# A change to a kernel

A Trainium2 kernel in raw Bass. Each change is traced through the code before it is run; then its result is given, and at the end why.

## The inputs

From the reference program:

~~~python
kernel_name = 'mk_macaron_d2_jaxref_r8_6e575e'
~~~

The reference program's inputs, by name, type and shape:

~~~text
L0_attn_x: float32 [1, 2048, 128]
L0_attn_Wq: float32 [256, 128]
L0_attn_Wkv_down: float32 [64, 128]
L0_attn_Wk_up: float32 [256, 64]
L0_attn_Wv_up: float32 [256, 64]
L0_attn_Wo: float32 [128, 256]
L0_ffn_Wr: float32 [128, 8]
L0_ffn_br: float32 [8]
L0_ffn_W1: float32 [8, 128, 512]
L0_ffn_b1: float32 [8, 512]
L0_ffn_W2: float32 [8, 512, 256]
L0_ffn_b2: float32 [8, 256]
L0_ffn_W3: float32 [8, 256, 128]
L0_ffn_b3: float32 [8, 128]
L1_attn_Wqkv: float32 [128, 384]
L1_attn_Wo: float32 [128, 128]
L1_ffn_router_w: float32 [32, 128]
L1_ffn_router_bias: float32 [32]
L1_ffn_gate_w: float32 [32, 128, 128]
L1_ffn_up_w: float32 [32, 128, 128]
L1_ffn_down_w: float32 [32, 128, 128]
L1_ffn_sgate_w: float32 [512, 128]
L1_ffn_sup_w: float32 [512, 128]
L1_ffn_sdown_w: float32 [128, 512]
~~~

## The kernel

This version passes the check below. Parts that the changes do not touch are left out, as marked.

~~~python
import numpy as np
import concourse.bass as bass
from concourse import mybir
# ... lines 4 to 9 stand in the diff
ACT = mybir.ActivationFunctionType
AX = mybir.AxisListType
P = 128
N = 2048
D = 128
NT = N // P
BANK = 512
NC4 = N // BANK
EPS = 1e-5
class Scope:
    used = []
    def __init__(self, nc, ctx, prefix):
        self.nc, self.ctx, self.prefix = nc, ctx, prefix
    def sb(self, name, shape, dt=F32):
        return self.ctx.enter_context(self.nc.sbuf_tensor(f"{self.prefix}_{name}", shape, dt))
    def ps(self, name, shape, dt=F32):
        return self.ctx.enter_context(self.nc.psum_tensor(f"{self.prefix}_{name}", shape, dt))
    def sem(self, name):
        s = self.nc.alloc_semaphore(f"{self.prefix}_{name}")
        Scope.used.append(s)
        return s
def clear_semaphores(nc):
    nc.clear_and_free_semaphores(Scope.used)
    nc.all_engine_barrier()
    Scope.used = []
class Arrivals:
# ... lines 36 to 43 left out
    def wait(self, engine, *names):
        for name in names:
            if name in self.sems:
                engine.wait_ge(self.sems[name], self.counts[name])
def layernorm_phase(nc, prefix, x_sb, xn, xnT, ident, sync_program=None):
    with ExitStack() as ctx:
        sc = Scope(nc, ctx, prefix)
# ... lines 51 to 65 left out
        block = ctx.enter_context(nc.Block())
        if sync_program:
            @block.sync
            def _(sp):
                sync_program(sp)
        @block.vector
        def _(dve):
# ... lines 73 to 81 left out
            for t in range(NT):
                dve.tensor_scalar(xn[:, t, :], x_sb[:, t, :], meanvar[:, t, 0:1], rstd[:, t:t + 1],
                                  ALU.subtract, ALU.mult).then_inc(xn_done, 1)
        @block.scalar
        def _(act):
            act.wait_ge(eps_set, 1)
            act.activation(warm[:, :], eps[:, :], ACT.Sqrt)
            act.wait_ge(var_done, NT)
            act.activation(std[:, :], meanvar[:, :, 1], ACT.Sqrt, bias=eps[:, 0:1]).then_inc(std_done, 1)
            for c in range(NC4):
                act.wait_ge(tp_done, 4 * (c + 1))
                act.copy(xnT[:, c * BANK:(c + 1) * BANK], tp[:, c, :]).then_inc(copied, 1)
            act.wait_ge(copied, NC4)
        @block.tensor
        def _(pe):
            for t in range(NT):
                pe.wait_ge(xn_done, t + 1)
                pe.transpose(tp[:, t // 4, (t % 4) * P:(t % 4 + 1) * P], xn[:, t, :], ident[:, :]).then_inc(tp_done, 1)
class AttnShape:
    def __init__(self, heads, hd, units):
        self.H, self.HD = heads, hd
        self.R = heads * hd
        self.RH = self.R // P
        self.U = units
        self.G = NC4 // units
        self.W = P // self.G
# ... lines 108 to 119 stand in the diff
    AHEAD = 12
# ... lines 121 to 142 stand in the diff
        mstack_in = [sc.sem(f"mstack_in{i}") for i in range(2)]
        sstack_in = [sc.sem(f"sstack_in{i}") for i in range(2)]
        maxrow_out = sc.sem("maxrow_out")
        maxrow_in = [sc.sem(f"maxrow_in{i}") for i in range(2)]
        v_in = sc.sem("v_in")
        m_done = sc.sem("m_done")
        m_used = sc.sem("m_used")
        s_done = sc.sem("s_done")
        exp_done = sc.sem("exp_done")
        pv_done = sc.sem("pv_done")
        o_copied = sc.sem("o_copied")
        parts_done = sc.sem("parts_done")
        split_step = sc.sem("split_step")
        own_step = sc.sem("own_step")
        norm_step = sc.sem("norm_step")
        block = ctx.enter_context(nc.Block())
# ... lines 159 to 183 left out
        def slot(h, par, idx):
# ... lines 185 to 193 left out
        def run_rounds(eng, one):
            with eng.Fori(0, H // 2 - 1) as i:
                for par in range(2):
                    one(i * 2 + par, par, "loop", lambda ahead, par=par: i + (par + ahead) // 2 + 1)
            for h, kind in ((H - 2, "second last"), (H - 1, "last")):
# ... lines 199 to 234 stand in the diff
                if kind != "last":
                    load_max_rows(h + 1, 1 - par)
            run_rounds(sp, one)
# ... lines 238 to 244 stand in the diff
                pool.memset(vh[i][:, :, HD:HD + 1], 1.0).then_inc(ones_set, 1)
                pool.wait_ge(ones_set, i + 1)
            def copy_v(h, par):
                pool.tensor_copy(vh[par][:, :, 0:HD], v_all[:, :, bass.ds(h * HD, HD)]).then_inc(v_in, 1)
# ... lines 249 to 256 left out
        def _(pe):
            def turn(number, slot, kind, what, h, par, loads):
                pe.wait_ge(m_used, number + 1)
                if kind == "m":
# ... lines 261 to 278 stand in the diff
                    for c in range(4):
                        last = pe.transpose(ps_m[:, slot, c * P:(c + 1) * P], src[:, c * P:(c + 1) * P], ident[:, :])
                    last.then_inc(m_done, 1)
            def score_chunk(h, par, q):
                s, g = q // G, q % G
# ... lines 284 to 294 stand in the diff
                if kt == 0:
                    pe.wait_ge(o_copied, h * U + (s // NT + 1))
                if s == 0:
                    pe.wait_ge(v_in, h + 1)
                for g in range(G):
                    last = pe.matmul(ps_o[g * W:(g + 1) * W, :], vh[par][:, kt, :], probs[:, (s * G + g) % SLOTS, :],
                                     start=(kt == 0), stop=(kt == NT - 1))
# ... lines 302 to 308 stand in the diff
                    score_chunk(h, par, s * G + g)
                    if between:
# ... lines 311 to 347 left out
        def _(act):
            act.sem_inc(exp_done, SBANKS)
            act.sem_inc(o_copied, 1)
            def exps(h, s):
                for q in range(s * G, (s + 1) * G):
                    act.wait_ge(s_done, h * CH + (q + 1))
# ... lines 354 to 360 stand in the diff
            def one(h, par, kind, loads):
                for s in range(1, STEPS):
# ... lines 363 to 365 left out
                if kind != "last":
                    exps(h + 1, 0)
                copy_out(h, par, U - 1)
            exps(0, 0)
# ... lines 370 to 383 stand in the diff
                dve.reduce_max(half_max[:, of, c // 2, c % 2:c % 2 + 1], ps_m[:, slot, :], AX.X).then_inc(m_used, 1)
            def split_max(number, of, h):
                dve.wait_ge(m_used, number + 3)
# ... lines 387 to 401 stand in the diff
                src = ps_m[:, slot, 0:BANK].rearrange("p (c g w) -> p g c w", c=4, g=G)
                dve.reciprocal(rsum[:, :, :], src[:, :, :, HD]).then_inc(norm_step, 1)
                dve.wait_ge(norm_step, h * U + (unit + 1))
# ... lines 405 to 409 left out
                last.then_inc(m_used, 1)
# ... lines 411 to 420 left out
            def one(h, par, kind, loads):
                base = turn_base(h)
                for idx, (_, k, what) in enumerate(rounds[kind]):
                    if k == "m":
                        ahead, c = what
                        read_max(base + idx, slot(h, par, idx), (par + ahead) % 2, c)
                        if c == MCH - 1:
                            split_max(base + idx, (par + ahead) % 2, h + ahead)
                    elif k == "t":
                        read_rows(base + idx, slot(h, par, idx), h + 1)
                    else:
# ... lines 432 to 453 stand in the diff
        block = ctx.enter_context(nc.Block())
        @block.tensor
        def _(pe):
            for c in range(NC4):
                if c >= 2:
                    pe.wait_ge(lat_copied, c - 1)
                pe.matmul(ps_lat[:, c % 2, :], w["kv_down"][:, :], xnT[:, c * BANK:(c + 1) * BANK],
# ... lines 461 to 467 stand in the diff
                                     start=True, stop=True)
                else:
                    pe.wait_ge(lat_copied, c + 1)
                    last = pe.matmul(ps[:, u % RING, :], w["k_up"][:, cols], latT[:, c * BANK:(c + 1) * BANK],
                                     start=True, stop=True)
                last.then_inc(proj_done, 1)
# ... lines 474 to 481 left out
        @block.scalar
        def _(act):
# ... lines 484 to 498 stand in the diff
                   .then_inc(v_copied, 1)
# ... lines 500 to 517 stand in the diff
                sp.wait_ge(low_done, u + 1)
                dst = (parts_q, parts_k)[which]
                sp.dma_start(dst[:, half * P:(half + 1) * P, c * BANK:(c + 1) * BANK].rearrange("a r n -> r a n"),
# ... lines 521 to 537 stand in the diff
        proj_done = sc.sem("proj_done")
# ... lines 539 to 546 stand in the diff
        block = ctx.enter_context(nc.Block())
        @block.tensor
        def _(pe):
            for u, (which, c) in enumerate(units):
# ... lines 551 to 555 left out
                last.then_inc(proj_done, 1)
# ... lines 557 to 561 left out
        def _(dve):
            dve.wait_ge(table_in, 32)
            for u in range(U + 2):
                if u < U:
                    which, c = units[u]
                    i, cols = u % RING, slice(c * BANK, (c + 1) * BANK)
                    dve.wait_ge(proj_done, u + 1)
                    if u >= RING:
                        dve.wait_ge(low_done, u - RING + 1)
# ... lines 571 to 604 stand in the diff
            act.wait_ge(v_copied, NC4)
        @block.sync
        def _(sp):
            sp.dma_start(cos[:, :], cos_dram).then_inc(table_in, 16)
            sp.dma_start(sin[:, :], sin_dram).then_inc(table_in, 16)
            for u, (which, c) in enumerate(units):
                sp.wait_ge(low_done, u + 1)
                dst = (parts_q, parts_k)[which]
                sp.dma_start(dst[:, :, c * BANK:(c + 1) * BANK].rearrange("a r n -> r a n"),
                             part[u % RING][:, :, :]).then_inc(part_out[u % RING], 16)
            for i in range(RING):
                sp.wait_ge(part_out[i], 16 * len([u for u in range(U) if u % RING == i]))
def attn_out_phase(nc, prefix, sh, attn_tok, w_o, x_sb, ident):
    with ExitStack() as ctx:
        sc = Scope(nc, ctx, prefix)
# ... lines 620 to 624 left out
        block = ctx.enter_context(nc.Block())
# ... lines 626 to 647 left out
        def _(act):
            for c in range(NC4):
                act.wait_ge(tp_done, c + 1)
                if c >= 2:
                    act.wait_ge(y_done, c - 1)
                act.copy(attT[c % 2][:, :, :], ps_t[:, c % 2, :, :]).then_inc(t_copied, 1)
        @block.vector
        def _(dve):
            for c in range(NC4):
                dve.wait_ge(y_done, c + 1)
                xs = x_sb[:, 4 * c:4 * c + 4, :].rearrange("p t d -> p (t d)")
                dve.tensor_tensor(xs, xs, ps_y[:, c % 2, :], ALU.add).then_inc(x_done, 1)
            dve.wait_ge(x_done, NC4)
class MoeShape:
    def __init__(self, name, experts, top, hidden):
        self.name, self.E, self.K, self.F = name, experts, top, hidden
        most = (N * top + experts * (P - 1)) // P
        self.TILES = -(-most // 4) * 4
def routing_phase(nc, prefix, ms, xnT, w_r, bias, softmax, place, weight, expert_row, ident, before, ones_bf,
                  arrivals):
    E, K, TILES = ms.E, ms.K, ms.TILES
    with ExitStack() as ctx:
        sc = Scope(nc, ctx, prefix)
# ... lines 671 to 683 left out
        count = sc.sb("count", [P, E, NT])
# ... lines 685 to 701 left out
        exp_done, shifted = sc.sem("exp_done"), sc.sem("shifted")
# ... lines 703 to 705 left out
        block = ctx.enter_context(nc.Block())
        per_token = lambda a: a.unsqueeze(2).to_broadcast([P, NT, E])
        @block.sync
        def _(sp):
            arrivals.wait(sp, f"{ms.name}_zeros", f"{ms.name}_shared")
        @block.gpsimd
        def _(pool):
            pool.iota(iota_e[:, :, :], pattern=[[0, NT], [1, E]], base=0, channel_multiplier=0,
                      allow_small_or_imprecise_dtypes=True)
            pool.iota(iota_p[:, :], pattern=[[0, 1]], base=0, channel_multiplier=1,
                      allow_small_or_imprecise_dtypes=True)
            pool.memset(ones_e[:, :], 1.0)
            pool.memset(first[:, :, :], 1.0).then_inc(consts, 1)
            pool.wait_ge(consts, 1)
            pool.memset(first[:, :, 0:1], 0.0).then_inc(consts, 1)
        @block.tensor
        def _(pe):
# ... lines 723 to 731 left out
            pe.matmul(ps_e[:, :], of_tile[:, :], ident[:, :], start=True, stop=True).then_inc(row_done, 1)
        if softmax:
            @block.scalar
            def _(act):
                act.wait_ge(shifted, 1)
                act.activation(score[:, :, :], logits[:, :, :], ACT.Exp).then_inc(exp_done, 1)
        @block.vector
        def _(dve):
            steps = [0]
            def then(ins):
                steps[0] += 1
                ins.then_inc(chain, 1)
                dve.wait_ge(chain, steps[0])
# ... lines 745 to 748 left out
            if softmax:
                then(dve.tensor_reduce(stat[:, :], logits[:, :, :], AX.X, ALU.max))
                dve.tensor_tensor(logits[:, :, :], logits[:, :, :], per_token(stat[:, :]), ALU.subtract).then_inc(shifted, 1)
                dve.wait_ge(exp_done, 1)
# ... lines 753 to 772 left out
            total = onehot[:, 0, :, :]
            if K == 1:
                dve.tensor_copy(taken[:, :, :], total).then_inc(taken_done, 1)
            else:
                then(dve.tensor_tensor(picked[:, 0, :, :], onehot[:, 0, :, :], onehot[:, 1, :, :], ALU.add))
                then(dve.tensor_tensor(picked[:, 1, :, :], onehot[:, 2, :, :], onehot[:, 3, :, :], ALU.add))
                dve.tensor_tensor(taken[:, :, :], picked[:, 0, :, :], picked[:, 1, :, :], ALU.add).then_inc(taken_done, 1)
# ... lines 780 to 803 left out
def dispatch_phase(nc, prefix, ms, xn, xnT, place, x_dram, shared, x_sb, arrivals):
    K = ms.K
    with ExitStack() as ctx:
        sc = Scope(nc, ctx, prefix)
# ... lines 808 to 820 left out
        block = ctx.enter_context(nc.Block())
        @block.sync
        def _(sp):
            arrivals.wait(sp, f"{ms.name}_experts")
        @block.gpsimd
        def _(pool):
            for t in range(NT):
                for k in range(K):
                    pool.indirect_dma_start(x_dram, bass.IndirectOffsetOnAxis(ap=place[:, k, t:t + 1], axis=0),
                                            xn[:, t, :], None).then_inc(rows_out, 16)
            pool.wait_ge(rows_out, 16 * NT * K)
# ... lines 832 to 857 left out
        def _(act):
            for n in range(NC4 * FS):
                act.wait_ge(gu_done, n + 1)
                if n >= 2:
                    act.wait_ge(hid_done, n - 1)
                act.activation(act_gate[n % 2][:, :], ps_g[:, n % 2, :], ACT.Silu).then_inc(silu_done, 1)
        @block.vector
        def _(dve):
            def add(c):
# ... lines 867 to 880 left out
def combine_phase(nc, prefix, ms, place, weight, y_dram, x_sb):
    K, RING = ms.K, 16
    with ExitStack() as ctx:
        sc = Scope(nc, ctx, prefix)
# ... lines 885 to 887 left out
        block = ctx.enter_context(nc.Block())
        @block.gpsimd
        def _(pool):
            for n in range(NT * K):
                t, k = n // K, n % K
                if n >= RING:
                    pool.wait_ge(added, n - RING + 1)
                pool.indirect_dma_start(got[:, n % RING, :], None, y_dram,
                                        bass.IndirectOffsetOnAxis(ap=place[:, k, t:t + 1], axis=0))\
                    .then_inc(row_in[n % RING], 16)
        @block.vector
        def _(dve):
            for n in range(NT * K):
                t, k = n // K, n % K
                dve.wait_ge(row_in[n % RING], 16 * (n // RING + 1))
                if k:
                    dve.wait_ge(added, n)
                w = weight[:, t, k:k + 1] if K > 1 else 0.5
                dve.scalar_tensor_tensor(x_sb[:, t, :], got[:, n % RING, :], w, x_sb[:, t, :], ALU.mult, ALU.add)\
                   .then_inc(added, 1)
            dve.wait_ge(added, NT * K)
def load_experts(eng, nc, expert_row, first, count):
    _, values = nc.values_load_multi_w_load_instructions(
        expert_row[0:1, bass.ds(first, count)], [eng.engine],
        skip_runtime_bounds_check_because="routing clamps every tile's expert to 0 .. E - 1")
    return values
def swiglu_experts_phase(nc, prefix, ms, w, expert_row, x_dram, y_dram, ident):
    GROUPS = ms.TILES // 4
    SIZE = 3 * P
    with ExitStack() as ctx:
        sc = Scope(nc, ctx, prefix)
# ... lines 919 to 938 left out
        block = ctx.enter_context(nc.Block())
        x_g = x_dram.rearrange("(g i p) d -> g p i d", i=4, p=P)
        y_g = y_dram.rearrange("(g i p) d -> g p i d", i=4, p=P)
        def run_bodies(eng, one, after=0):
# ... lines 943 to 952 left out
        def _(sp):
            def load(g, par):
                sp.dma_start(x_in[par][:, :, :], x_g[bass.ds(g, 1), :, :, :].rearrange("o p i d -> (o p) i d"))\
                  .then_inc(loaded[par], 16)
# ... lines 957 to 1067 left out
def gelu_experts_phase(nc, prefix, ms, w, expert_row, x_dram, y_dram, ident):
# ... lines 1069 to 1071 left out
    with ExitStack() as ctx:
        sc = Scope(nc, ctx, prefix)
# ... lines 1074 to 1082 left out
        ones = sc.sb("ones", [1, P])
# ... lines 1084 to 1094 left out
        block = ctx.enter_context(nc.Block())
        x_t = x_dram.rearrange("(t p) d -> t p d", p=P)
        y_t = y_dram.rearrange("(t p) d -> t p d", p=P)
        def run_bodies(eng, one, after=0):
# ... lines 1099 to 1108 left out
        def _(sp):
            def load(t, par):
                sp.dma_start(x_in[par][:, :], x_t[bass.ds(t, 1), :, :].rearrange("o p d -> (o p) d")).then_inc(loaded[par], 16)
# ... lines 1112 to 1125 left out
        def _(pe):
            def transpose(t, par, uses):
                pe.wait_ge(loaded[par], uses * 16 + 16)
                pe.wait_ge(xT_done, t + 1)
                pe.transpose(ps_t[:, par, 0:P], x_in[par][:, :], ident[:, :]).then_inc(t_done, 1)
# ... lines 1131 to 1175 left out
        def _(act):
# ... lines 1177 to 1179 left out
            def copy_xT(t, par):
                act.wait_ge(t_done, t + 1)
                act.wait_ge(h1_done, t * F1 + F1)
                act.copy(xT[par][:, :], ps_t[:, par, 0:P]).then_inc(xT_done, 1)
# ... lines 1184 to 1207 left out
        def _(dve):
            dve.memset(ones[:, :], 1.0).then_inc(ones_set, 1)
# ... lines 1210 to 1216 left out
            def stage3(t, par, e):
                dve.wait_ge(y_done, t + 1)
                dve.tensor_copy(b3[par][:, :], w["b3"][:, bass.ds(e * D, D)])
                dve.tensor_copy(w3[par][:, :, :].rearrange("p f d -> p (f d)"),
                                w["w3"][:, bass.ds(e * F2 * D, F2 * D)]).then_inc(w3_staged, 1)
            def copy_y(t, par, uses):
# ... lines 1223 to 1225 left out
                dve.tensor_copy(y[par][:, :], ps_y[:, par, 0:D]).then_inc(y_copied, 1)
# ... lines 1227 to 1249 left out
L0_ATTN = AttnShape(8, 32, 2)
L1_ATTN = AttnShape(16, 8, 1)
L0_MOE = MoeShape("L0", 8, 1, 512)
L1_MOE = MoeShape("L1", 32, 4, 128)
def moe_layer(nc, prefix, ms, w, x_sb, ident, before, ones_bf, x_dram, y_dram, arrivals, start_loads):
    clear_semaphores(nc)
    with ExitStack() as ctx:
        sc = Scope(nc, ctx, prefix)
        xn = sc.sb("xn", [P, NT, D])
        xnT = sc.sb("xnT", [P, N])
# ... lines 1260 to 1263 left out
        rows = slice(0, ms.TILES * P)
        def sync_program(sp):
            start_loads(sp)
            arrivals.wait(sp, f"{ms.name}_router")
# ... lines 1268 to 1271 left out
        experts = swiglu_experts_phase if softmax else gelu_experts_phase
        experts(nc, prefix + "e", ms, w, expert_row, x_dram[rows, :], y_dram[rows, :], ident)
        combine_phase(nc, prefix + "c", ms, place, weight, y_dram[rows, :], x_sb)
# ... lines 1275 to 1284 stand in the diff
    with ExitStack() as ctx:
# ... lines 1286 to 1294 stand in the diff
            with ExitStack() as inner:
                s2 = Scope(nc, inner, "const")
                x_in, made, zeros_set = s2.sem("x_in"), s2.sem("made"), s2.sem("zeros_set")
                block = inner.enter_context(nc.Block())
                @block.sync
                def _(sp):
                    sp.dma_start(x_sb[:, :, :], a["x"].rearrange("(t p) d -> p t d", p=P)).then_inc(x_in, 16)
                    start_L0_loads(sp, zeros_set)
                    sp.wait_ge(x_in, 16)
                @block.vector
                def _(dve):
                    dve.memset(zeros[:, :], 0.0).then_inc(zeros_set, 1)
# ... lines 1307 to 1317 stand in the diff
                                       pattern=[[1, P]], channel_multiplier=-1).then_inc(made, 1)
                    pool.wait_ge(made, 2)
                    pool.wait_ge(zeros_set, 1)
        def start_zeros(sp, name, first, last):
# ... lines 1322 to 1340 stand in the diff
              "router": sc.sb("router0", [P, L0_MOE.E]), "router_bias": sc.sb("router_bias0", [P, L0_MOE.E])}
        aw0 = {"q": sc.sb("wq", [P, L0_ATTN.R]), "kv_down": sc.sb("kv_down", [P, 64]),
               "k_up": sc.sb("k_up", [64, L0_ATTN.R]), "v_up": sc.sb("v_up", [64, L0_ATTN.R]),
# ... lines 1344 to 1354 left out
        def start_L0_more(sp):
            for dst, src in ((aw0["q"][:, :], a["L0_wq"]), (aw0["kv_down"][:, :], a["L0_kv_down"]),
                             (aw0["k_up"][:, :], a["L0_k_up"]), (aw0["v_up"][:, :], a["L0_v_up"]),
                             (aw0["o"][:, :, :], a["L0_wo"].rearrange("(r p) d -> p r d", p=P))):
                arrivals.start(sp, "L0_attention", dst, src)
        constants()
        moe = lambda p, loads: moe_layer(nc, p, L0_MOE, w0, x_sb, ident, before, ones_bf, x_dram, y_dram, arrivals, loads)
# ... lines 1362 to 1369 stand in the diff
        aw1 = {"qkv": sc.sb("wqkv", [P, 2, 2, P]), "v": sc.sb("wv", [P, P]), "o": sc.sb("wo1", [P, 1, D])}
        def start_L1_loads(sp):
# ... lines 1372 to 1388 left out
        moe = lambda p: moe_layer(nc, p, L1_MOE, w1, x_sb, ident, before, ones_bf, x_dram, y_dram, arrivals, nothing)
        if do("m3"):
# ... lines 1391 to 1398 stand in the diff
            stored = Scope(nc, last, "out").sem("stored")
            block = last.enter_context(nc.Block())
            @block.sync
            def _(sp):
                sp.dma_start(out.rearrange("(t p) d -> p t d", p=P), x_sb[:, :, :]).then_inc(stored, 16)
                sp.wait_ge(stored, 16)
def lay_out(i):
# ... lines 1406 to 1431 left out
    qkv = i["L1_attn_Wqkv"].reshape(P, 3, 16, 2, 4)
# ... lines 1433 to 1437 left out
    a["cos"] = f(np.tile(np.cos(angle), (32, 1)).astype(np.float32))
    a["sin"] = f(np.tile(np.concatenate([-np.sin(angle), np.sin(angle)]), (16, 1)).astype(np.float32))
# ... lines 1440 to 1453 left out
~~~

## The check

Each version is built for the chip and then run in the instruction-level simulator with its race detector on. The run must end, and the outputs must be finite and agree with the reference within bounds. A version can fail by a data race, a semaphore race, a deadlock, NaN or inf, wrong values, a read of memory that it has not written, or a refusal by the build. The simulator fills memory that was never written with NaN and refuses most reads of bytes that still belong to an earlier tile. The race detector takes semaphore waits and drains, with what follows from them, as order. Queue order serves between TensorE's matmuls and transposes, except in the row-tile case below; on another engine it does not order a compute instruction's write after an earlier compute instruction's read, whatever the distance. It also counts as data races, when nothing orders them, two engines on one PSUM bank and 32-partition quadrant, reads included; two matmuls from different row tiles of one tiling mode into one bank and quadrant; and two Pool instructions in which different Q7 cores both read or both write the same 16 partitions, the cores being counted from each operand's start partition. A wait on an engine's compute instruction covers its earlier compute instructions. Most reads of SBUF or PSUM bytes last written under another tensor's name are refused, padding included.

## Change 1, to the kernel above

~~~diff
--- before.py
+++ after.py
@@ -4,6 +4,7 @@
 from contextlib import ExitStack
 F32 = mybir.dt.float32
 BF16 = mybir.dt.bfloat16
+FP16 = mybir.dt.float16
 I32 = mybir.dt.int32
 U32 = mybir.dt.uint32
 ALU = mybir.AluOpType
@@ -108,12 +109,56 @@
         self.STEPS = units * NT
         self.CH = self.STEPS * self.G
         self.MPS = 32 // self.STEPS
-        self.terms = [(0, 0), (0, 1), (1, 0), (1, 1), (0, 2), (2, 0)]
-        self.per = min(P // hd, 6)
-        self.stacks = 2 if hd * 6 > 96 else 1
-        self.K_MAX = max(96, self.per * hd)
+        self.terms = [(0, 0), (0, 1), (1, 0)] + ([(1, 1)] if hd * 4 <= 96 else [])
         self.ROW_MAX = 96
-def scores_phase(nc, prefix, sh, parts_q, parts_k, max_dram, v_all, attn_tok, ident, ident_bf, scale):
+        self.SUM_MAX = 2.0 ** 15
+def scales_phase(nc, prefix, sh, q_weights, k_weights, scale, ones, scales):
+    weights = q_weights + k_weights
+    W = len(weights)
+    with ExitStack() as ctx:
+        sc = Scope(nc, ctx, prefix)
+        square = [sc.sb(f"square{i}", [P, w.shape[1]]) for i, w in enumerate(weights)]
+        total = sc.sb("total", [P, W])
+        norm = sc.sb("norm", [P, W])
+        bound = sc.sb("bound", [P, 2])
+        power = sc.sb("power", [P, 2])
+        two_over = sc.sb("two_over", [P, 2])
+        ps = sc.ps("ps", [P, W])
+        step, summed, rooted = sc.sem("step"), sc.sem("summed"), sc.sem("rooted")
+        block = ctx.enter_context(nc.Block())
+        @block.tensor
+        def _(pe):
+            pe.wait_ge(step, W + 2)
+            pe.matmul(ps[:, :], ones[:, :], total[:, :], start=True, stop=True).then_inc(summed, 1)
+        @block.scalar
+        def _(act):
+            act.wait_ge(summed, 1)
+            act.activation(norm[:, :], ps[:, :], ACT.Sqrt).then_inc(rooted, 1)
+        @block.vector
+        def _(dve):
+            count = [0]
+            def then(ins):
+                count[0] += 1
+                ins.then_inc(step, 1)
+                dve.wait_ge(step, count[0])
+            then(dve.memset(total[:, :], 0.0))
+            for i, w in enumerate(weights):
+                K = w.shape[0]
+                then(dve.tensor_tensor(square[i][0:K, :], w, w, ALU.mult))
+                last = dve.tensor_reduce(total[0:K, i:i + 1], square[i][0:K, :], AX.X, ALU.add)
+            then(last)
+            dve.wait_ge(rooted, 1)
+            if len(k_weights) == 2:
+                then(dve.tensor_tensor(norm[:, 1:2], norm[:, 1:2], norm[:, 2:3], ALU.mult))
+            then(dve.tensor_scalar(bound[:, :], norm[:, 0:2], float(1.01 * D ** 0.5), float(2.0 ** -60), ALU.mult, ALU.max))
+            EXPONENT = 0x7F800000
+            as_int = lambda t: t[:, :].bitcast(I32)
+            dve.tensor_scalar(as_int(power), as_int(bound), EXPONENT, None, ALU.bitwise_and)
+            then(dve.tensor_scalar(as_int(two_over), as_int(bound), EXPONENT, EXPONENT, ALU.bitwise_and, ALU.bitwise_xor))
+            dve.tensor_scalar(scales[:, 0:2], two_over[:, :], sh.SUM_MAX / 4, None, ALU.mult)
+            then(dve.tensor_scalar(power[:, :], power[:, :], 2 / sh.SUM_MAX, None, ALU.mult))
+            then(dve.scalar_tensor_tensor(scales[:, 2:3], power[:, 0:1], float(scale), power[:, 1:2], ALU.mult, ALU.mult))
+def scores_phase(nc, prefix, sh, parts_q, parts_k, max_dram, v_all, attn_tok, ident, ident_h, exp_scale):
     H, HD, G, W, U, STEPS, CH = sh.H, sh.HD, sh.G, sh.W, sh.U, sh.STEPS, sh.CH
     MCH, SLOTS, SBANKS, SHIFT = 32, 8, 3, 3
     TURNS = MCH + 1 + U
@@ -121,22 +166,24 @@
     LEAD = MCH + AHEAD + 1
     with ExitStack() as ctx:
         sc = Scope(nc, ctx, prefix)
-        mq = [sc.sb(f"mq{i}", [P, N], BF16) for i in range(2)]
-        mk = [sc.sb(f"mk{i}", [P, N], BF16) for i in range(2)]
-        sq = [[sc.sb(f"sq{i}_{j}", [P, N], BF16) for j in range(sh.stacks)] for i in range(2)]
-        sk = [[sc.sb(f"sk{i}_{j}", [P, N], BF16) for j in range(sh.stacks)] for i in range(2)]
+        ROW_MAX = sh.ROW_MAX
+        TERM_ROWS = len(sh.terms) * HD
+        LOAD = 2 * 16 * len(sh.terms)
+        mq = [sc.sb(f"mq{i}", [P, N], FP16) for i in range(2)]
+        mk = [sc.sb(f"mk{i}", [P, N], FP16) for i in range(2)]
+        sq = [sc.sb(f"sq{i}", [P, N], FP16) for i in range(2)]
+        sk = [sc.sb(f"sk{i}", [P, N], FP16) for i in range(2)]
         vh = [sc.sb(f"vh{i}", [P, NT, W]) for i in range(2)]
         probs = sc.sb("probs", [P, SLOTS, BANK])
         half_max = sc.sb("half_max", [P, 2, NT, 2])
         row_max = sc.sb("row_max", [P, NT])
-        max_parts = sc.sb("max_parts", [P, 2, NT], BF16)
-        max_rows = sc.sb("max_rows", [2 * NT, P], BF16)
+        max_parts = sc.sb("max_parts", [P, 2, NT], FP16)
+        max_rows = sc.sb("max_rows", [2 * NT, P], FP16)
         o_sb = [sc.sb(f"o_sb{i}", [P, BANK]) for i in range(2)]
         rsum = sc.sb("rsum", [P, G, 4])
         ps_m = sc.ps("ps_m", [P, 2, 2 * BANK])
         ps_s = sc.ps("ps_s", [P, SBANKS, BANK])
         ps_o = sc.ps("ps_o", [P, BANK])
-        CLEAR = 2 * HD if sh.stacks == 2 else 0
         mcleared = sc.sem("mcleared")
         scleared = sc.sem("scleared")
         ones_set = sc.sem("ones_set")
@@ -199,36 +246,37 @@
                 one(h, h % 2, kind, lambda ahead, h=h: (h + ahead) // 2 + 1)
         @block.sync
         def _(sp):
-            def load(stack_q, stack_k, terms, h, sem):
-                for r, (a, b) in enumerate(terms):
+            def load(stack_q, stack_k, h, sem):
+                for r, (a, b) in enumerate(sh.terms):
                     rows = slice(r * HD, (r + 1) * HD)
                     sp.dma_start(stack_q[rows, :], parts_q[a, bass.ds(h * HD, HD), :]).then_inc(sem, 16)
                     sp.dma_start(stack_k[rows, :], parts_k[b, bass.ds(h * HD, HD), :]).then_inc(sem, 16)
             def load_max_stack(h, par):
-                load(mq[par], mk[par], sh.terms[:sh.per], h, mstack_in[par])
-            def load_score_stacks(h, par):
-                for j in range(sh.stacks):
-                    load(sq[par][j], sk[par][j], sh.terms[j * sh.per:(j + 1) * sh.per], h, sstack_in[par])
+                load(mq[par], mk[par], h, mstack_in[par])
+            def load_score_stack(h, par):
+                load(sq[par], sk[par], h, sstack_in[par])
             def load_max_rows(h, par):
                 sp.wait_ge(m_used, 2 + t_turn(h) + 1)
                 sp.dma_start(max_dram, max_rows[:, :]).then_inc(maxrow_out, 16)
                 sp.wait_ge(maxrow_out, (h + 1) * 16)
-                sp.dma_start(sq[par][-1][sh.ROW_MAX:sh.ROW_MAX + 2, :],
+                sp.dma_start(sq[par][ROW_MAX:ROW_MAX + 2, :],
                              max_dram.rearrange("(a t) n -> a (t n)", a=2)).then_inc(maxrow_in[par], 16)
-            if sh.stacks == 1:
+            if TERM_ROWS < ROW_MAX:
                 sp.wait_ge(mcleared, 1)
             load_max_stack(0, 0)
-            sp.wait_ge(scleared, 1)
-            load_score_stacks(0, 0)
-            if sh.stacks == 1:
+            if TERM_ROWS < ROW_MAX:
+                sp.wait_ge(scleared, 1)
+            load_score_stack(0, 0)
+            if TERM_ROWS < ROW_MAX:
                 sp.wait_ge(mcleared, 2)
             load_max_stack(1, 1)
-            sp.wait_ge(scleared, 2)
+            if TERM_ROWS < ROW_MAX:
+                sp.wait_ge(scleared, 2)
             load_max_rows(0, 0)
             def one(h, par, kind, loads):
                 if kind != "last":
                     sp.wait_ge(s_done, h * CH + 1)
-                    load_score_stacks(h + 1, 1 - par)
+                    load_score_stack(h + 1, 1 - par)
                 if kind == "loop":
                     sp.wait_ge(m_done, turn_base(h) + 1)
                     load_max_stack(h + 2, par)
@@ -238,7 +286,7 @@
         @block.gpsimd
         def _(pool):
             for i in range(2):
-                pool.memset(sk[i][-1][sh.ROW_MAX:sh.ROW_MAX + 2, :], -1.0).then_inc(own_step, 1)
+                pool.memset(sk[i][ROW_MAX:ROW_MAX + 2, :], -sh.SUM_MAX).then_inc(own_step, 1)
                 pool.wait_ge(own_step, 2 * i + 1)
                 pool.memset(vh[i][:, :, HD:], 0.0).then_inc(own_step, 1)
                 pool.wait_ge(own_step, 2 * i + 2)
@@ -261,18 +309,18 @@
                     ahead, c = what
                     of = (par + ahead) % 2
                     if c == 0:
-                        pe.wait_ge(mstack_in[of], loads(ahead) * (32 * sh.per))
+                        pe.wait_ge(mstack_in[of], loads(ahead) * LOAD)
                     t, half = c // 2, c % 2
                     for b in range(2):
                         col = (2 * half + b) * BANK
                         last = pe.matmul(ps_m[:, slot, b * BANK:(b + 1) * BANK],
-                                         mq[of][0:sh.K_MAX, t * P:(t + 1) * P],
-                                         mk[of][0:sh.K_MAX, col:col + BANK], start=True, stop=True)
+                                         mq[of][0:ROW_MAX, t * P:(t + 1) * P],
+                                         mk[of][0:ROW_MAX, col:col + BANK], start=True, stop=True)
                     last.then_inc(m_done, 1)
                 elif kind == "t":
                     pe.wait_ge(parts_done, h + 2)
-                    pe.transpose(ps_m[0:2 * NT, slot, 0:P // 2].bitcast(BF16),
-                                 max_parts[:, :, :].rearrange("p a t -> p (a t)"), ident_bf[:, :]).then_inc(m_done, 1)
+                    pe.transpose(ps_m[0:2 * NT, slot, 0:P // 2].bitcast(FP16),
+                                 max_parts[:, :, :].rearrange("p a t -> p (a t)"), ident_h[:, :]).then_inc(m_done, 1)
                 else:
                     pe.wait_ge(o_copied, h * U + what + 2)
                     src = o_sb[what if U == 2 else par]
@@ -284,11 +332,8 @@
                 kt, col = s % NT, (s // NT * G + g) * BANK
                 before = q - SBANKS if q >= SBANKS else max(c for c in range(CH) if c % SBANKS == q) - CH
                 pe.wait_ge(exp_done, h * CH + (SBANKS + before + 1))
-                for j in range(sh.stacks):
-                    rows = P if j < sh.stacks - 1 else sh.ROW_MAX + 2
-                    last = pe.matmul(ps_s[:, q % SBANKS, :], sk[par][j][0:rows, kt * P:(kt + 1) * P],
-                                     sq[par][j][0:rows, col:col + BANK], start=(j == 0), stop=(j == sh.stacks - 1))
-                last.then_inc(s_done, 1)
+                pe.matmul(ps_s[:, q % SBANKS, :], sk[par][0:ROW_MAX + 2, kt * P:(kt + 1) * P],
+                          sq[par][0:ROW_MAX + 2, col:col + BANK], start=True, stop=True).then_inc(s_done, 1)
             def probs_v(h, par, s):
                 kt = s % NT
                 pe.wait_ge(exp_done, h * CH + (SBANKS + G * (s + 1)))
@@ -302,7 +347,7 @@
                 last.then_inc(pv_done, 1)
             def step(h, par, s, between, before, loads_of):
                 if s == 0:
-                    pe.wait_ge(sstack_in[par], loads_of * (32 * 6))
+                    pe.wait_ge(sstack_in[par], loads_of * LOAD)
                     pe.wait_ge(maxrow_in[par], loads_of * 16)
                 between = list(between)
                 for g in range(G):
@@ -354,7 +399,7 @@
                     if q == s * G:
                         act.wait_ge(pv_done, h * STEPS + (s + 1))
                     act.activation(probs[:, q % SLOTS, :], ps_s[:, q % SBANKS, :], ACT.Exp,
-                                   scale=scale).then_inc(exp_done, 1)
+                                   scale=exp_scale).then_inc(exp_done, 1)
             def copy_out(h, par, unit):
                 act.wait_ge(pv_done, h * STEPS + (FREE_STEPS + (unit + 1) * NT))
                 act.copy(o_sb[unit if U == 2 else par][:, :], ps_o[:, :]).then_inc(o_copied, 1)
@@ -370,14 +415,14 @@
             run_rounds(act, one)
         @block.vector
         def _(dve):
-            for i in range(2):
-                for stack in ([] if sh.stacks == 2 else [mq[i], mk[i]]):
-                    last = dve.memset(stack[CLEAR:sh.ROW_MAX, :].bitcast(U32), 0)
-                if sh.stacks == 1:
+            if TERM_ROWS < ROW_MAX:
+                for i in range(2):
+                    for stack in (mq[i], mk[i]):
+                        last = dve.memset(stack[0:ROW_MAX, :].bitcast(U32), 0)
                     last.then_inc(mcleared, 1)
-                for stack in (sq[i][-1], sk[i][-1]):
-                    last = dve.memset(stack[CLEAR:sh.ROW_MAX, :].bitcast(U32), 0)
-                last.then_inc(scleared, 1)
+                    for stack in (sq[i], sk[i]):
+                        last = dve.memset(stack[0:ROW_MAX, :].bitcast(U32), 0)
+                    last.then_inc(scleared, 1)
             dve.sem_inc(m_used, 2)
             def read_max(number, slot, of, c):
                 dve.wait_ge(m_done, number + 1)
@@ -387,15 +432,15 @@
                 dve.tensor_tensor(row_max[:, :], half_max[:, of, :, 0], half_max[:, of, :, 1],
                                   ALU.max).then_inc(split_step, 1)
                 dve.wait_ge(split_step, h * 2 + 1)
-                dve.tensor_copy(max_parts[:, 0, :], row_max[:, :]).then_inc(split_step, 1)
+                dve.tensor_scalar(max_parts[:, 0, :], row_max[:, :], 1 / sh.SUM_MAX, None, ALU.mult).then_inc(split_step, 1)
                 dve.wait_ge(split_step, h * 2 + 2)
-                dve.tensor_tensor(max_parts[:, 1, :], row_max[:, :], max_parts[:, 0, :],
-                                  ALU.subtract).then_inc(parts_done, 1)
+                dve.scalar_tensor_tensor(max_parts[:, 1, :], row_max[:, :], 1 / sh.SUM_MAX, max_parts[:, 0, :],
+                                         ALU.mult, ALU.subtract).then_inc(parts_done, 1)
             def read_rows(number, slot, h):
                 dve.wait_ge(m_done, number + 1)
                 if not (type(h) is int and h == 0):
                     dve.wait_ge(maxrow_out, h * 16)
-                dve.tensor_copy(max_rows[:, :], ps_m[0:2 * NT, slot, 0:P // 2].bitcast(BF16)).then_inc(m_used, 1)
+                dve.tensor_copy(max_rows[:, :], ps_m[0:2 * NT, slot, 0:P // 2].bitcast(FP16)).then_inc(m_used, 1)
             def read_out(number, slot, unit, h):
                 dve.wait_ge(m_done, number + 1)
                 dve.wait_ge(m_used, number + 2)
@@ -432,22 +477,20 @@
                         read_out(base + idx, slot(h, par, idx), what, h)
             run_rounds(dve, one)
             dve.wait_ge(m_used, turn_base(H - 1) + len(rounds["last"]) + 2)
-def qkv_latent_phase(nc, prefix, sh, xnT, w, parts_q, parts_k, v_all):
+def qkv_latent_phase(nc, prefix, sh, xnT, w, parts_q, parts_k, v_all, scales):
     with ExitStack() as ctx:
         sc = Scope(nc, ctx, prefix)
         RANK = w["kv_down"].shape[1]
         RING, VRING = 4, 2
         latT = sc.sb("latT", [RANK, N])
-        part = [sc.sb(f"part{i}", [P, 3, BANK], BF16) for i in range(RING)]
-        rest = [sc.sb(f"rest{i}", [P, BANK]) for i in range(RING)]
+        part = [sc.sb(f"part{i}", [P, 2, BANK], FP16) for i in range(RING)]
         ps = sc.ps("ps", [P, RING, BANK])
         ps_lat = sc.ps("ps_lat", [RANK, 2, BANK])
         ps_v = sc.ps("ps_v", [P, VRING, BANK])
         lat_done, lat_copied = sc.sem("lat_done"), sc.sem("lat_copied")
         proj_done = sc.sem("proj_done")
         v_done, v_copied = sc.sem("v_done"), sc.sem("v_copied")
-        high_done, mid_done = sc.sem("high_done"), sc.sem("mid_done")
-        rest_done, low_done = sc.sem("rest_done"), sc.sem("low_done")
+        high_done, low_done = sc.sem("high_done"), sc.sem("low_done")
         part_out = [sc.sem(f"part_out{i}") for i in range(RING)]
         units = [(which, half, c) for which in (1, 0) for half in range(sh.RH) for c in range(NC4)]
         n_v = NT * sh.R // BANK
@@ -461,7 +504,7 @@
                           start=True, stop=True).then_inc(lat_done, 1)
             for u, (which, half, c) in enumerate(units):
                 if u >= RING:
-                    pe.wait_ge(rest_done, u - RING + 1)
+                    pe.wait_ge(low_done, u - RING + 1)
                 cols = slice(half * P, (half + 1) * P)
                 if which == 0:
                     last = pe.matmul(ps[:, u % RING, :], w["q"][:, cols], xnT[:, c * BANK:(c + 1) * BANK],
@@ -484,15 +527,12 @@
             for c in range(NC4):
                 act.wait_ge(lat_done, c + 1)
                 act.copy(latT[:, c * BANK:(c + 1) * BANK], ps_lat[:, c % 2, :]).then_inc(lat_copied, 1)
-            for u in range(len(units) + 1):
-                if u < len(units):
-                    act.wait_ge(proj_done, u + 1)
-                    if u >= RING:
-                        act.wait_ge(part_out[u % RING], 16 * (u // RING))
-                    act.copy(part[u % RING][:, 0, :], ps[:, u % RING, :]).then_inc(high_done, 1)
-                if u:
-                    act.wait_ge(rest_done, u)
-                    act.copy(part[(u - 1) % RING][:, 1, :], rest[(u - 1) % RING][:, :]).then_inc(mid_done, 1)
+            for u, (which, half, c) in enumerate(units):
+                act.wait_ge(proj_done, u + 1)
+                if u >= RING:
+                    act.wait_ge(part_out[u % RING], 16 * (u // RING))
+                act.activation(part[u % RING][:, 0, :], ps[:, u % RING, :], ACT.Copy,
+                               scale=scales[:, which:which + 1]).then_inc(high_done, 1)
             for b in range(n_v):
                 act.wait_ge(v_done, b + 1)
                 act.copy(v_all[:, 2 * b:2 * b + 2, :].rearrange("p t r -> p (t r)"), ps_v[:, b % VRING, :])\
@@ -500,18 +540,11 @@
             act.wait_ge(v_copied, n_v)
         @block.vector
         def _(dve):
-            for u in range(len(units) + 1):
-                if u < len(units):
-                    dve.wait_ge(high_done, u + 1)
-                    if u >= RING:
-                        dve.wait_ge(low_done, u - RING + 1)
-                    i = u % RING
-                    dve.tensor_tensor(rest[i][:, :], ps[:, i, :], part[i][:, 0, :], ALU.subtract).then_inc(rest_done, 1)
-                if u:
-                    dve.wait_ge(mid_done, u)
-                    i = (u - 1) % RING
-                    dve.tensor_tensor(part[i][:, 2, :], rest[i][:, :], part[i][:, 1, :],
-                                      ALU.subtract).then_inc(low_done, 1)
+            for u, (which, half, c) in enumerate(units):
+                i = u % RING
+                dve.wait_ge(high_done, u + 1)
+                dve.scalar_tensor_tensor(part[i][:, 1, :], ps[:, i, :], scales[:, which:which + 1], part[i][:, 0, :],
+                                         ALU.mult, ALU.subtract).then_inc(low_done, 1)
         @block.sync
         def _(sp):
             for u, (which, half, c) in enumerate(units):
@@ -521,17 +554,16 @@
                              part[u % RING][:, :, :]).then_inc(part_out[u % RING], 16)
             for i in range(RING):
                 sp.wait_ge(part_out[i], 16 * (len(units) // RING))
-def qkv_rope_phase(nc, prefix, sh, xnT, w, cos_dram, sin_dram, parts_q, parts_k, v_all):
+def qkv_rope_phase(nc, prefix, sh, xnT, w, cos_dram, sin_dram, parts_q, parts_k, v_all, scales):
     with ExitStack() as ctx:
         sc = Scope(nc, ctx, prefix)
         RING, PRING = 3, 2
         cos = sc.sb("cos", [P, N])
         sin = sc.sb("sin", [P, N])
-        part = [sc.sb(f"part{i}", [P, 3, BANK], BF16) for i in range(RING)]
+        part = [sc.sb(f"part{i}", [P, 2, BANK], FP16) for i in range(RING)]
         with_cos = [sc.sb(f"with_cos{i}", [P, BANK]) for i in range(RING)]
         with_sin = [sc.sb(f"with_sin{i}", [P, BANK]) for i in range(RING)]
         rotated = with_cos
-        rest = [sc.sb(f"rest{i}", [P, BANK]) for i in range(RING)]
         ps = sc.ps("ps", [P, PRING, 2, BANK])
         ps_v = sc.ps("ps_v", [P, NC4, BANK])
         table_in = sc.sem("table_in")
@@ -539,8 +571,7 @@
         v_done, v_copied = sc.sem("v_done"), sc.sem("v_copied")
         table_used = sc.sem("table_used")
         rot_done = sc.sem("rot_done")
-        high_done, mid_done = sc.sem("high_done"), sc.sem("mid_done")
-        rest_done, low_done = sc.sem("rest_done"), sc.sem("low_done")
+        high_done, low_done = sc.sem("high_done"), sc.sem("low_done")
         part_out = [sc.sem(f"part_out{i}") for i in range(RING)]
         units = [(which, c) for c in range(NC4) for which in range(2)]
         U = len(units)
@@ -571,34 +602,25 @@
                     dve.tensor_tensor(with_cos[i][:, :], ps[:, u % PRING, 0, :], cos[:, cols], ALU.mult)
                     dve.tensor_tensor(with_sin[i][:, :], ps[:, u % PRING, 1, :], sin[:, cols], ALU.mult)\
                        .then_inc(table_used, 1)
-                if 1 <= u <= U:
-                    i = (u - 1) % RING
-                    dve.wait_ge(high_done, u)
-                    dve.tensor_tensor(rest[i][:, :], rotated[i][:, :], part[i][:, 0, :], ALU.subtract)\
-                       .then_inc(rest_done, 1)
+                if u >= 2:
+                    i, which = (u - 2) % RING, units[u - 2][0]
+                    dve.wait_ge(high_done, u - 1)
+                    dve.scalar_tensor_tensor(part[i][:, 1, :], rotated[i][:, :], scales[:, which:which + 1],
+                                             part[i][:, 0, :], ALU.mult, ALU.subtract).then_inc(low_done, 1)
                 if u < U:
                     dve.wait_ge(table_used, u + 1)
                     i = u % RING
                     dve.tensor_tensor(rotated[i][:, :], with_cos[i][:, :], with_sin[i][:, :], ALU.add)\
                        .then_inc(rot_done, 1)
-                if u >= 2:
-                    i = (u - 2) % RING
-                    dve.wait_ge(mid_done, u - 1)
-                    dve.tensor_tensor(part[i][:, 2, :], rest[i][:, :], part[i][:, 1, :], ALU.subtract)\
-                       .then_inc(low_done, 1)
         @block.scalar
         def _(act):
-            for u in range(U + 1):
-                if u < U:
-                    i = u % RING
-                    act.wait_ge(rot_done, u + 1)
-                    if u >= RING:
-                        act.wait_ge(part_out[i], 16 * (u // RING))
-                    act.copy(part[i][:, 0, :], rotated[i][:, :]).then_inc(high_done, 1)
-                if u:
-                    i = (u - 1) % RING
-                    act.wait_ge(rest_done, u)
-                    act.copy(part[i][:, 1, :], rest[i][:, :]).then_inc(mid_done, 1)
+            for u, (which, c) in enumerate(units):
+                i = u % RING
+                act.wait_ge(rot_done, u + 1)
+                if u >= RING:
+                    act.wait_ge(part_out[i], 16 * (u // RING))
+                act.activation(part[i][:, 0, :], rotated[i][:, :], ACT.Copy,
+                               scale=scales[:, which:which + 1]).then_inc(high_done, 1)
             for c in range(NC4):
                 act.wait_ge(v_done, 4 * (c + 1))
                 act.copy(v_all[:, 4 * c:4 * c + 4, :].rearrange("p t r -> p (t r)"), ps_v[:, c, :]).then_inc(v_copied, 1)
@@ -1275,10 +1297,10 @@
 def build(nc, a, out, only=None):
     x_dram = nc.dram_tensor("x_by_expert", [L1_MOE.TILES * P, D], F32, kind="Internal").ap()
     y_dram = nc.dram_tensor("y_by_expert", [L1_MOE.TILES * P, D], F32, kind="Internal").ap()
-    max_dram = nc.dram_tensor("max_rows", [2 * NT, P], BF16, kind="Internal").ap()
+    max_dram = nc.dram_tensor("max_rows", [2 * NT, P], FP16, kind="Internal").ap()
     parts = {}
     for n, sh in ((0, L0_ATTN), (1, L1_ATTN)):
-        parts[n] = [nc.dram_tensor(f"parts_{s}{n}", [3, sh.R, N], BF16, kind="Internal").ap() for s in "qk"]
+        parts[n] = [nc.dram_tensor(f"parts_{s}{n}", [2, sh.R, N], FP16, kind="Internal").ap() for s in "qk"]
     ZERO = 8
     do = lambda name: only is None or name in only
     Scope.used = []
@@ -1286,9 +1308,10 @@
         sc = Scope(nc, ctx, "all")
         x_sb = sc.sb("x", [P, NT, D])
         ident = sc.sb("ident", [P, P])
-        ident_bf = sc.sb("ident_bf", [P, P], BF16)
+        ident_h = sc.sb("ident_h", [P, P], FP16)
         before = sc.sb("before", [P, P], BF16)
         ones_bf = sc.sb("ones_bf", [P, P], BF16)
+        ones = sc.sb("ones", [P, P])
         zeros = sc.sb("zeros", [P, ZERO * D])
         arrivals = Arrivals(nc)
         def constants():
@@ -1307,11 +1330,12 @@
                 @block.gpsimd
                 def _(pool):
                     pool.memset(ident[:, :], 0.0)
-                    pool.memset(ident_bf[:, :], 0.0)
+                    pool.memset(ident_h[:, :], 0.0)
                     pool.memset(ones_bf[:, :], 1.0)
+                    pool.memset(ones[:, :], 1.0)
                     pool.memset(before[:, :], 1.0).then_inc(made, 1)
                     pool.wait_ge(made, 1)
-                    for m in (ident, ident_bf):
+                    for m in (ident, ident_h):
                         pool.affine_select(out=m[:, :], in_=m[:, :], compare_op=ALU.not_equal, fill=1.0, base=0,
                                            pattern=[[-1, P]], channel_multiplier=1)
                     pool.affine_select(out=before[:, :], in_=before[:, :], compare_op=ALU.is_gt, fill=0.0, base=0,
@@ -1322,19 +1346,21 @@
             for z in range(first // ZERO, last // ZERO):
                 arrivals.start(sp, name, x_dram[z * ZERO * P:(z + 1) * ZERO * P, :].rearrange("(p i) d -> p (i d)", p=P),
                                zeros[:, :])
-        def attention(prefix, n, sh, qkv, w_o, scale, sync_program):
+        def attention(prefix, n, sh, qkv, q_weights, k_weights, w_o, scale, sync_program):
             clear_semaphores(nc)
             with ExitStack() as inner:
                 s2 = Scope(nc, inner, prefix)
                 v_all = s2.sb("v_all", [P, NT, sh.R])
+                scales = s2.sb("scales", [P, 3])
                 with ExitStack() as norm:
                     s3 = Scope(nc, norm, prefix + "n")
                     xn = s3.sb("xn", [P, NT, D])
                     xnT = s3.sb("xnT", [P, N])
                     layernorm_phase(nc, prefix + "l", x_sb, xn, xnT, ident, sync_program)
-                    qkv(prefix + "q", xnT, v_all)
+                    scales_phase(nc, prefix + "c", sh, q_weights, k_weights, scale, ones, scales)
+                    qkv(prefix + "q", xnT, v_all, scales)
                 attn_tok = s2.sb("attn_tok", [P, NT, sh.R])
-                scores_phase(nc, prefix + "s", sh, parts[n][0], parts[n][1], max_dram, v_all, attn_tok, ident, ident_bf, scale)
+                scores_phase(nc, prefix + "s", sh, parts[n][0], parts[n][1], max_dram, v_all, attn_tok, ident, ident_h, scales[:, 2:3])
                 attn_out_phase(nc, prefix + "o", sh, attn_tok, w_o, x_sb, ident)
         w0 = {"w1": sc.sb("w1", [P, L0_MOE.E * 516]), "w2": sc.sb("w2", [P, L0_MOE.E * 1026]),
               "w3": sc.sb("w3", [P, L0_MOE.E * 2 * D]), "b3": sc.sb("b3", [1, L0_MOE.E * D]),
@@ -1362,8 +1388,8 @@
         if do("m1"):
             moe("m1", start_L0_more)
         if do("a1"):
-            attention("a1", 0, L0_ATTN, lambda p, xnT, v: qkv_latent_phase(nc, p, L0_ATTN, xnT, aw0, *parts[0], v),
-                      aw0["o"], 32 ** -0.5, lambda sp: arrivals.wait(sp, "L0_attention"))
+            attention("a1", 0, L0_ATTN, lambda p, xnT, v, scales: qkv_latent_phase(nc, p, L0_ATTN, xnT, aw0, *parts[0], v, scales),
+                      [aw0["q"][:, :]], [aw0["kv_down"][:, :], aw0["k_up"][:, :]], aw0["o"], 32 ** -0.5, lambda sp: arrivals.wait(sp, "L0_attention"))
         shared = {"gate": sc.sb("sgate", [P, 4 * P]), "up": sc.sb("sup", [P, 4 * P]), "down": sc.sb("sdown", [P, 4, D])}
         w1 = {"experts": sc.sb("experts", [P, L1_MOE.E * 3 * P]), "router": sc.sb("router1", [P, L1_MOE.E]),
               "router_bias": sc.sb("router_bias1", [P, L1_MOE.E]), "shared": shared}
@@ -1391,8 +1417,9 @@
             moe("m3")
         if do("a2"):
             attention("a2", 1, L1_ATTN,
-                      lambda p, xnT, v: qkv_rope_phase(nc, p, L1_ATTN, xnT, aw1, a["cos"], a["sin"], *parts[1], v),
-                      aw1["o"], 8 ** -0.5, lambda sp: arrivals.wait(sp, "L1_attention"))
+                      lambda p, xnT, v, scales: qkv_rope_phase(nc, p, L1_ATTN, xnT, aw1, a["cos"], a["sin"], *parts[1], v,
+                                                               scales),
+                      [aw1["qkv"][:, 0, 0, :]], [aw1["qkv"][:, 1, 0, :]], aw1["o"], 8 ** -0.5, lambda sp: arrivals.wait(sp, "L1_attention"))
         if do("m4"):
             moe("m4")
         with ExitStack() as last:
~~~

### Trace

1. Hunks in order.
- `FP16` is added. `terms` now has 3 or 4 pairs, and `per`, `stacks` and `K_MAX` are gone. `SUM_MAX = 2.0 ** 15` is new.
- `scales_phase` is new: SBUF `square*`, `total`, `norm`, `bound`, `power`, `two_over`; PSUM `ps`; semaphores `step`, `summed`, `rooted`; output `scales[P,3]`.
- `scores_phase`: stacks become FP16 with one stack per parity. `LOAD` replaces the count constants. Clears happen only if `TERM_ROWS < ROW_MAX`. The max rows are divided by `SUM_MAX`, and the exp scale is an operand.
- The latent and rope phases make two parts instead of three. `rest`, `mid_done` and `rest_done` are gone.
- Build: `parts_*` are `[2, R, N]` FP16, `ident_h` and `ones` are new, and `attention` passes weight lists.

2. `scales_phase` counts. DVE increments `step` for the memset (1), then once per `square` (W), then for `then(last)`, giving W+2. L0 has W=3, so 5; L1 has W=2, so 4. PE waits `W + 2`. Reduces before the last carry no increment, but a wait on DVE's later instruction covers them. Column i of `total` is written after the memset's wait, and the columns are disjoint. `k_up` has 64 rows, and rows 64..127 of its column keep the memset's 0, so no NaN enters the matmul.

3. Does `rooted` close a cycle? DVE waits `rooted`, ACT waits `summed`, and PE waits `step` W+2, already reached. No cycle. Later `step` increments only raise a value that PE has passed.

4. Operands. `ones` is `[128,128]` fp32 and `total` is `[128,W]`, so the output `[128,W]` fits one bank, and every partition gets each column's sum of squares. `ones` is set by Pool before `made` reaches 1, inside the constants block. The weights have arrived: `sync_program` waits on `L0_attention` or `L1_attention` inside the earlier layernorm block. For latent, `norm` columns 1 and 2 are multiplied into 1, behind `then`.

5. The exponent arithmetic. With biased exponent e, `power` is 2^(e-127). The XOR gives exponent 255-e, which is 2^(128-e), or 2/power. `scales[:,0:2]` is 2/power x 8192 = 16384/power. Since bound < 2 x power, a scaled element stays below 32768, under FP16's 65504. `power` becomes power/16384, and column 2 is scale x both, exactly the undoing factor. The floor 2^-60 keeps e away from 0. Bit operations take raw 32-bit immediates on the Vector engine, as the Trainium skill states in its scalar-operand page. How the builder encodes the Python integer is not printed, and a legal int32 view carries it.
Ordering: the `power` mask has no own increment, but `two_over` follows it with `then`. `scales[:,0:2]` is covered by the next `then`.

6. Is the bound true? A layernormed row has norm at most sqrt(128), so a head's q norm is at most sqrt(D) times the Frobenius norm. Rotation keeps norms. The scaled q·k is therefore at most 2^30, and after division by `SUM_MAX` at most 2^15, so the max parts fit FP16. The exact layout of `wqkv` is left out.

7. Does FP16 lose small values? For L0, typical q is about 2^14.5/181, near 128. Typical k is about 2^14.5/1448, near 16. A low part of k then has magnitude near 2^-8 and error near 2^-19, above the subnormal step 2^-24. The dropped (1,1) term for L0 is about 2^-22 relative. The row max in two parts is only a per-row shift common to numerator and sum, so its rounding cancels. `-sh.SUM_MAX` times max/`SUM_MAX` restores the max.

8. Stack rows. L0: 3 x 32 = 96 = `ROW_MAX`. DMA fills rows 0..95 of all stacks, and `sq` rows 96..97 come from `load_max_rows` and `sk` rows from Pool's memset. Reading `0:ROW_MAX + 2` touches 98 written rows, and `mq`/`mk` read 0..95. L1: 4 x 8 = 32, so rows 32..95 need the clear.

9. Clear order for L1. DVE does mq0, mk0 then `mcleared` 1; sq0, sk0 then `scleared` 1; then 2 and 2. SP waits 1 before each first load, `mcleared` 2 before load 1, and `scleared` 2 before `load_max_rows(0, 0)`. sq1 is loaded in `one(0)`, later on SP. PE's wait on the DMA semaphore carries the clear with it. For L0 neither increment nor printed wait exists. The matching `if` guards both sides; lines 159 to 183, 249 to 256 and 411 to 420 are left out.

10. Load counts. A load issues 2 x len(terms) DMAs of 16: 96 for L0, 128 for L1. `LOAD` = 2 x 16 x len(terms) is the same. The reload guards `s_done` h x CH+1 and `m_done` are kept; each `score_chunk` still increments `s_done` once, now on its only matmul.

11. The transpose: `max_parts` viewed `[128,32]` FP16 with `ident_h` FP16, output `[32,128]` FP16 over 64 words. Pairs are aligned with an even count, and input and output dtypes match. `max_dram` is FP16, so no HWDGE casts. The STT in `split_max` waits `split_step` h x 2 + 2 before reading part 0.

12. Latent ring of 4. u=0: PE, `proj_done` 1, ACT high, `high_done` 1, DVE low, `low_done` 1, SP DMA. u=4: PE waits `low_done` 1, which implies that both readers of bank 0 are finished. ACT waits `part_out[0]` 16 before overwriting part 0. Does DVE overwrite part 1 too early? Its wait on `high_done` 5 carries ACT's wait. ACT and DVE never share a bank at once, since DVE waits for ACT on that unit and ACT moves to the next bank. Last u=15 (L0 has 2 x 2 x 4 = 16 units) behaves alike. The STT has one PSUM input.

13. Removed waits: `mid_done` and `rest_done` guarded the third part and `rest`, whose buffers are gone; in the latent phase PE's wait on `rest_done` before it rewrites a bank of `ps` is now a wait on `low_done`. `scales[:, which]` uses 0 for q and 1 for k, matching `(parts_q, parts_k)[which]`.

14. Rope ring of 3. Iteration u=3 waits `low_done` 1, issued at iteration 2, so no deadlock. Low of unit u-2 waits `high_done` u-1, and ACT needed `rot_done` u-1, given at iteration u-2. ACT's reading of `rotated[0]` for unit 0 precedes low 0, so the write of `with_cos[0]` at u=3 is behind both. `with_sin[0]` was read by an add before low 0, covered. The tail u=8 and 9 does units 6 and 7. `part[i]` reuse goes through `part_out` as in step 12.

15. The Copy with a `[P,1]` scale: ACTIVATE takes per-partition scale pointers. Multiplication by a power of two is exact on both ACT and DVE, so high and low agree. `scales` lives in the `s2` scope through `scores_phase`, with block ends between.

16. Space: two-stack L0 loses 16 KiB, and additions are 512 B plus small tensors. One more semaphore net per attention.

17. Weighing: no ordering, count or value fault appeared. The riskiest new access is the uncleared L0 stack read `0:ROW_MAX + 2`, closed by 3 x 32 = 96 loaded rows and `LOAD`. What remains is builder treatment of the integer immediate and the Copy scale operand. The forecast is that it passes.

Verdict before the run: it passes the check (chance of passing: 82 in 100).

### Result

The version was refused by the build.

~~~text
AssertionError: ran out of SBUF while allocating tensor a2s_o_sb1 (dt.float32[128, 512]); need 2048B, have 1728B (base=227616, top=229344)
  line 1419, in build: attention("a2", 1, L1_ATTN,
  line 1363, in attention: scores_phase(nc, prefix + "s", sh, parts[n][0], parts[n][1], max_dram, v_all, attn_tok, ident, ident_h, scales[:, 2:3])
  line 182, in scores_phase: o_sb = [sc.sb(f"o_sb{i}", [P, BANK]) for i in range(2)]
  line 25, in sb: return self.ctx.enter_context(self.nc.sbuf_tensor(f"{self.prefix}_{name}", shape, dt))
~~~

## Trying a fix

Allocating `a2s_o_sb1` needs 2048 B, but from base 227616 to top 229344 only 1728 B remain: 320 B short. `rsum`, `[P, 4, 4]` in fp32, then needs another 64 B. L1 already had one stack per parity, and FP16 is as wide as BF16, so `scores_phase` gives back nothing there. The change instead adds `ones`, 128 x 4 = 512 B per partition for all of `build`, and `scales`, 12 B before padding, live through scores. Step 16 credited only L0's saving. The repair must free at least 384 B while keeping `scales`, which the exponentials read. Only the matmul in `scales_phase` reads `ones`; allocating and filling it there releases it before `scores_phase` and leaves 1728 + 512 = 2240 B for 2112 B.

~~~diff
--- before.py
+++ after.py
@@ -113,5 +113,5 @@
         self.ROW_MAX = 96
         self.SUM_MAX = 2.0 ** 15
-def scales_phase(nc, prefix, sh, q_weights, k_weights, scale, ones, scales):
+def scales_phase(nc, prefix, sh, q_weights, k_weights, scale, scales):
     weights = q_weights + k_weights
     W = len(weights)
@@ -119,4 +119,5 @@
         sc = Scope(nc, ctx, prefix)
         square = [sc.sb(f"square{i}", [P, w.shape[1]]) for i, w in enumerate(weights)]
+        ones = sc.sb("ones", [P, P])
         total = sc.sb("total", [P, W])
         norm = sc.sb("norm", [P, W])
@@ -142,4 +143,5 @@
                 ins.then_inc(step, 1)
                 dve.wait_ge(step, count[0])
+            dve.memset(ones[:, :], 1.0)
             then(dve.memset(total[:, :], 0.0))
             for i, w in enumerate(weights):
@@ -1312,5 +1314,4 @@
         before = sc.sb("before", [P, P], BF16)
         ones_bf = sc.sb("ones_bf", [P, P], BF16)
-        ones = sc.sb("ones", [P, P])
         zeros = sc.sb("zeros", [P, ZERO * D])
         arrivals = Arrivals(nc)
@@ -1333,5 +1334,4 @@
                     pool.memset(ident_h[:, :], 0.0)
                     pool.memset(ones_bf[:, :], 1.0)
-                    pool.memset(ones[:, :], 1.0)
                     pool.memset(before[:, :], 1.0).then_inc(made, 1)
                     pool.wait_ge(made, 1)
@@ -1358,5 +1358,5 @@
                     xnT = s3.sb("xnT", [P, N])
                     layernorm_phase(nc, prefix + "l", x_sb, xn, xnT, ident, sync_program)
-                    scales_phase(nc, prefix + "c", sh, q_weights, k_weights, scale, ones, scales)
+                    scales_phase(nc, prefix + "c", sh, q_weights, k_weights, scale, scales)
                     qkv(prefix + "q", xnT, v_all, scales)
                 attn_tok = s2.sb("attn_tok", [P, NT, sh.R])
~~~

At `o_sb1` 2240 B are free; both remaining tensors take 2112 B, leaving 128 B. The vector memset of `ones` precedes the counted memset of `total`, so PE's wait for `W + 2` covers it and no count moves. The short scales phase holds far less than the rope tables. Remaining risk is a hidden value fault, chiefly the integer immediates or FP16 precision, since this build stopped before simulation. Chance of passing: 84 in 100.

The patched version passed the check.

The pass confirms that both attention phases now fit, and that filling `ones` under the existing `step` count gives right values and no race; the patched version was not run on a chip. It cures the fault for the check and keeps the whole change. It gives up a single fill of `ones` on Pool for one Vector fill per attention. The `s3` scope in `attention` would serve as well.

## Why change 1 failed

The deciding rule is the allocator's limit: all tensors live at once must fit below its top, on every partition, and a tensor of an outer scope counts in each phase inside it. Before the change, at least 1728 + 512 + 12 = 2252 B stood free at that allocation, against 2112 B for the last two tensors. The old kernel was protected by that narrow margin.

On a chip. The build refuses this version, so no program exists and nothing reaches a chip.

The trace in hindsight. Step 16 went wrong: "two-stack L0 loses 16 KiB, and additions are 512 B plus small tensors". The saving is right for L0 only, and no total was formed for L1. Step 17 therefore left space out of its list of what remains, and its forecast of a pass was wrong.

Printed shapes would have shown it. In bytes per partition, the constants with `x`, `zeros` and `ones` take 14080, the L0 weights 66048 (`aw0["o"]` inferred from its rearrange), `shared` 6144, the other L1 MoE weights 49408, and `aw1` 3072. Then `v_all` and `attn_tok` take 16384, and `scores_phase` up to `o_sb0` takes 55936. With 12 for `scales` this is 211084.

The Trainium skill's SBUF page gives 224 KiB active less 16 KiB of DMA scratch, about 208 KiB, or about 212,800 B. Only about 1,700 B remain for a 2048 B tensor. The message has 1728 B; padding and unprinted tensors may explain a small difference.

Step 5 left open how the builder encodes the integer immediates, and step 17 added the Copy scale operand. The patched version keeps both and passes, so neither was a fault for the check. Step 7's typical magnitudes were estimates.

To carry over. When a change adds a tensor to a scope that encloses several phases, add up the live bytes of each phase, separately for each configuration that shares its code. A saving in one layer's shape, here the second stack of L0, gives the other layer nothing.
